# A change to a kernel

A Trainium2 kernel in raw Bass. Each change is traced through the code before it is run; then its result is given, and at the end why.

## The inputs

From the reference program:

~~~python
kernel_name = 'mk_vit_tower_d2_tok_img1024_r4_e45bf7'
~~~

The reference program's inputs, by name, type and shape:

~~~text
x: float32 [32, 3, 96, 96]
L0_tok_W_lin: float32 [256, 768]
L0_tok_b_lin: float32 [256]
L0_tok_class_token: float32 [1, 1, 256]
L0_tok_position_embeddings: float32 [1, 37, 256]
L0_attn_wq: float32 [16, 64, 256]
L0_attn_wk: float32 [16, 64, 256]
L0_attn_wv: float32 [16, 64, 256]
L0_attn_wo: float32 [256, 1024]
L0_ffn_w1: float32 [256, 1024]
L0_ffn_b1: float32 [1024]
L0_ffn_w2: float32 [1024, 256]
L0_ffn_b2: float32 [256]
L1_attn_Wq: float32 [256, 1024]
L1_attn_Wk: float32 [256, 1024]
L1_attn_Wv: float32 [256, 1024]
L1_attn_Wo: float32 [1024, 256]
L1_attn_bo: float32 [256]
L1_ffn_gate_weight: float32 [8, 256]
L1_ffn_w1: float32 [8, 1024, 256]
L1_ffn_b1: float32 [8, 1024]
L1_ffn_w2: float32 [8, 256, 1024]
L1_ffn_b2: float32 [8, 256]
~~~

## The kernel

This version passes the check below. Parts that the changes do not touch are left out, as marked.

~~~python
from contextlib import ExitStack
import concourse.bass as bass
from concourse import mybir
F32 = mybir.dt.float32
F32R = mybir.dt.float32r
BF16 = mybir.dt.bfloat16
I32 = mybir.dt.int32
ALU = mybir.AluOpType
ACT = mybir.ActivationFunctionType
AX_X = mybir.AxisListType.X
P = 128
B, C, IMG, PATCH = 32, 3, 96, 16
SIDE = IMG // PATCH
TOK = SIDE * SIDE + 1
D = 256
KD = D // P
KF = C * PATCH * PATCH // P
HEADS, DH = 16, 64
HD = HEADS * DH
KO = HD // P
FF = 1024
KH = FF // P
E = 8
TOPK = 4 * 256 * 6
NLOG = B * TOK * E
GI = 3
GW = GI * TOK + 1
NG = -(-B // GI)
NTOK = [min(GI, B - g * GI) * TOK for g in range(NG)]
T = (NG - 1) * GW + NTOK[-1]
VLAG = 2
LAG = 3
GC = 3
CW = GC * GW
NC = -(-NG // GC)
CHUNKS = [(c * CW, min(CW, T - c * CW)) for c in range(NC)]
MW = 2 * -(-T // (2 * NC))
MCHUNKS = [(c * MW, min(MW, T - c * MW)) for c in range(NC)]
GROUPS = [list(range(c * GC, min((c + 1) * GC, NG))) for c in range(NC)]
QH = 4
NQ = HEADS // QH
QUADS = [(c, g, t) for c in range(NC) for g in GROUPS[c] for t in range(NQ)]
EPS = 1e-5
UNIT = 256.0
MAGIC = 1.5 * 2.0 ** 23
KNOT = 64.0
MAGIC_KNOT = MAGIC * KNOT
BL = 32
BIG = 3.4028234663852886e38
S_POS = 0
S_CLS = S_POS + KD * TOK
S_BLIN = S_CLS + KD
S_BO = S_BLIN + KD
# ... lines 54 to 57 left out
S_GATE = S_B2M + KD * E
S_END = S_GATE + KD * E
SPLITS = 4
NP = KH * NC // 2
PIECE = KD * 1024
WSLOTS = 4
def vit_tower(nc, x, w_lin, weights, small, ident_in, mask_in, b1_in, out):
    with ExitStack() as ctx:
        def sb(name, shape, dt=F32):
            return ctx.enter_context(nc.sbuf_tensor(name, shape, dt))
        def sem(name):
            return ctx.enter_context(nc.semaphore(name))
# ... lines 70 to 74 left out
        work = sb("work", [P, HEADS, CW])
        vbuf = sb("vbuf", [P, 2, HD])
        probs = sb("probs", [P, 4, QH * GW])
        probsT = sb("probsT", [P, 2, QH * GW])
# ... lines 79 to 89 left out
        identb = sb("identb", [P, P], BF16)
        maskb = sb("maskb", [P, 2, QH, GW], BF16)
# ... lines 92 to 94 left out
        c_knot0 = sb("c_knot0", [P, 1])
        c_knot1 = sb("c_knot1", [P, 1])
        negmax = sb("negmax", [P, 4 * QH])
        maxes = sb("maxes", [P, 4 * QH])
        sums = sb("sums", [P, 4 * QH])
        rsum = sb("rsum", [P, 4 * QH])
        count = sb("count", [P, 2])
# ... lines 102 to 110 left out
        bank = {n: ctx.enter_context(nc.psum_tensor(n, [P, 512], F32))
                for n in ("D0", "D1", "S0", "S1", "T0", "T1", "O0", "O1")}
        BD = [bank["D0"], bank["D1"]]
        BS = [bank["S0"], bank["S1"]]
        BT = [bank["T0"], bank["T1"]]
        BO = [bank["O0"], bank["O1"]]
        BH = BD + BS
        small_in = sem("small_in")
        mats_in = sem("mats_in")
        raw_in = [sem("raw_in0"), sem("raw_in1")]
        patch_in = [sem(f"patch_in{n}") for n in range(NC - 1)]
# ... lines 122 to 140 left out
        qk_act = [sem(f"qk_act{n}") for n in range(2)]
# ... lines 142 to 144 left out
        s_mm = [sem(f"s_mm{n}") for n in range(2)]
        s_max = [sem(f"s_max{n}") for n in range(2)]
        s_exp = [sem(f"s_exp{n}") for n in range(2)]
# ... lines 148 to 150 left out
        t_dve = [sem(f"t_dve{n}") for n in range(2)]
        o_mm = [sem(f"o_mm{n}") for n in range(2)]
        o_high = [sem(f"o_high{n}") for n in range(2)]
        o_low = [sem(f"o_low{n}") for n in range(2)]
# ... lines 155 to 188 left out
        FIRST_W = 1 + NC
        NSTART = FIRST_W + 1
        NPIECE = FIRST_W + len(weights)
        def piece_split(i):
            return (start_split, i + 1) if i < NSTART else (pool_split, i - NSTART + 1)
        def piece_place(i):
            if i == 0:
                return [wslot[:, WSLOTS - 1, k, 0:KF * D] for k in range(2)]
            if i < FIRST_W:
                c = i - 1
                return [hid[:, c % 2, k, 0:KF * CHUNKS[c][1]] for k in range(2)]
            return [wslot[:, (i - FIRST_W) % WSLOTS, k, :] for k in range(2)]
        def piece_raw(i):
            if 2 <= i <= 3:
                n = KF * CW
                return work[:, :, :].rearrange("p m n -> p (m n)")[:, (i - 2) * n:(i - 2) * n + piece_size(i)]
            if i == 4:
                return vbuf[:, :, :].rearrange("p s n -> p (s n)")[:, 0:piece_size(i)]
            return raw[:, (i if i < 2 else i - 3) % 2, 0:piece_size(i)]
        def landed(eng, i):
            if 2 <= i <= 4:
                eng.wait_ge(patch_in[i - 2], 16)
            else:
                k = i if i < 2 else i - 3
                eng.wait_ge(raw_in[k % 2], 16 * (k // 2 + 1))
        def piece_size(i):
            return KF * D if i == 0 else KF * CHUNKS[i - 1][1] if i < FIRST_W else PIECE
# ... lines 216 to 226 left out
        W_QKVO = [0, 6]
        W_FF, W_MOE = 4, 10
        def weight(j, k, width):
            return wslot[:, j % WSLOTS, k, :].rearrange("p (a n) -> p a n", n=width)
        def wait_weight(eng, j):
            eng.wait_ge(*piece_split(FIRST_W + j))
        def heads(t):
            return [2 * QH * (t // 2) + t % 2 + 2 * i for i in range(QH)]
        def cols(g):
            return slice(g * GW, g * GW + NTOK[g])
# ... lines 237 to 246 left out
        def ff_rows(p, k):
            c, m = 2 * p // KH, 2 * p % KH
            return hid[:, c % 2, k, :].rearrange("p (m n) -> p m n", n=CW)[:, m:m + 2, 0:CHUNKS[c][1]]
        def moe_add(pool, e, c, dc):
            a, w = MCHUNKS[c]
            j = (e * NC + c) * KD + dc
            pool.wait_ge(m_y, j + 1)
            if j >= KD * NC:
                pool.wait_ge(h_moe, j - KD * NC + 1)
            nc.gpsimd.tensor_tensor(h[:, dc, a:a + w], h[:, dc, a:a + w], moe_y(j)[:, 0:w],
                                    ALU.add).then_inc(h_moe, 1)
        def moe_first(pool, j):
            c, dc = j // KD, j % KD
            a, w = MCHUNKS[c]
            pool.wait_ge(gb_act, c + 1)
            pool.wait_ge(m_y, j + 1)
            y = moe_y0(j)[:, 0:w]
            nc.gpsimd.tensor_tensor(y, y, moe_gate(0, c)[:, 0:w], ALU.mult).then_inc(y0_gated, 1)
            pool.wait_ge(y0_gated, j + 1)
            nc.gpsimd.tensor_tensor(h[:, dc, a:a + w], h[:, dc, a:a + w], y, ALU.add).then_inc(h_moe, 1)
        def moe_y0(j):
            return vbuf[:, j // 3, j % 3 * CW:(j % 3 + 1) * CW] if j < 6 else probs[:, j - 6, 0:CW]
        def moe_g(s):
            return work[:, s % 4, :]
        def moe_y(j):
            return work[:, 4 + j % 4, :]
        def moe_gate(e, c):
            return work[:, 8 + (e % 2) * NC + c, :]
        def heads_out(k, c, t, a, nt):
            m = QH * (t // 2)
            return hid[:, c % 2, k, :].rearrange("p (m n) -> p m n", n=CW)[:, m:m + QH, a:a + nt]
        def out_pair(pair, nt):
            return BO[pair % 2][:, 0:QH * GW].rearrange("p (m n) -> p m n", n=GW)[:, :, 0:nt]
        def quads(c):
            mine = [q for q in range(len(QUADS)) if QUADS[q][0] == c]
            tail = LAG + VLAG
            n = 2 * KO // tail
            steps = [(q, None, ()) for q in mine]
            for k in range(tail):
                ms = range(k * n, (k + 1) * n if k < tail - 1 else 2 * KO) if c + 1 < NC else ()
                steps.append((mine[-1] + 1 + k, k, ms))
            return mine, steps
        def qk_sides(l, c):
            if c == 0:
                sides = [(2 * l, i) for i in range(2 - l, NC)]
                return {5 * k: v for k, v in enumerate(sides)}, {5 * k + 4: v for k, v in enumerate(sides)}
            if c == 1:
                return {}, {}
            return {2 * KO - 4: (2 * l + 1, c - 2)}, {2 * KO - 1: (2 * l + 1, c - 2)}
        block = ctx.enter_context(nc.Block())
        @block.sync
        def _(sp):
            for i in range(NPIECE):
# ... lines 300 to 311 left out
                if 0 < i < FIRST_W:
                    dst = dst.rearrange("p (k n) -> p k n", k=KF)
                sp.dma_start(dst, src).then_inc(patch_in[i - 2] if 2 <= i <= 4 else raw_in[(i if i < 2 else i - 3) % 2], 16)
                if i == 1:
                    sp.dma_start(prm[:, :], small).then_inc(small_in, 16)
# ... lines 317 to 334 left out
            def split(i):
                pool.wait_ge(high_ready, i + 1)
                high, low = piece_place(i)
                nc.gpsimd.tensor_tensor(low, piece_raw(i), high.bitcast(F32), ALU.subtract).then_inc(pool_split, 1)
            def split_part(i, k):
                pool.wait_ge(high_ready, i + 1)
                high, low = piece_place(i)
                sl = slice(k * PIECE // SPLITS, (k + 1) * PIECE // SPLITS)
                nc.gpsimd.tensor_tensor(low[:, sl], piece_raw(i)[:, sl], high.bitcast(F32)[:, sl],
                                        ALU.subtract).then_inc(pool_split if k == SPLITS - 1 else pool_part, 1)
# ... lines 345 to 393 left out
        def _(pe):
            def hidden(slot, kk, a, w):
                return [hid[:, slot, k, kk * CW + a:kk * CW + a + w] for k in range(2)]
            def normed(kk, sl):
                return [xn[:, k, kk, sl] for k in range(2)]
# ... lines 399 to 409 left out
            NORMED = [h_set, h_attn[0], h_ff, h_attn[1]]
            def mean(n, c):
                a, w = CHUNKS[c]
                pe.wait_ge(NORMED[n], KD * (c + 1))
                if c >= 1:
                    pe.wait_ge(ln_xc[n], c)
                for k in range(KD):
                    mm = pe.matmul(BT[0][:, 0:w], mean_w[:, :], h[:, k, a:a + w],
                                   start=(k == 0), stop=(k == KD - 1))
                mm.then_inc(ln_mean[n], 1)
            def variance(n, c):
                a, w = CHUNKS[c]
                pe.wait_ge(ln_sq[n], c + 1)
                if c >= 1:
                    pe.wait_ge(ln_out[n], c)
                for k in range(KD):
                    mm = pe.matmul(BT[1][:, 0:w], mean_w[:, :], sq[:, k, 0:w],
                                   start=(k == 0), stop=(k == KD - 1))
                mm.then_inc(ln_var[n], 1)
            def attention(l, n):
                q_w, k_w, v_w, o_w = (W_QKVO[l] + i for i in range(4))
                def project_qk(c, ms):
                    if not ms:
                        return
                    a, w = CHUNKS[c]
                    means, variances = qk_sides(l, c)
                    if 0 in ms:
                        pe.wait_ge(ln_out[n], c + 1)
                    for m in ms:
                        j = 2 * KO * c + m
                        wj = (q_w, k_w)[m // KO]
                        if c == 0 and m % KO == 0:
                            wait_weight(pe, wj)
                        if m >= 4:
                            pe.wait_ge(qk_act[l], j - 3)
                        elif m < 2 and c >= 1:
                            pe.wait_ge((v_act, v_dve)[m][l], GROUPS[c - 1][-1] + 1)
                        elif c >= 1:
                            pe.wait_ge(s_exp[l], QH * (quads(c - 1)[0][-1] + m - 2))
                        elif m < 2 and l == 0:
                            pe.wait_ge(h_set, KD * (NC - 1) + m + 1)
                        elif l == 1 and c == 0:
                            pe.wait_ge(ff_t, KH * NC - 3 + m)
                        mc = m % KO
                        split_products(pe, BH[m % 4][:, 0:w],
                                       lambda i: [weight(wj, k, HD)[:, i, mc * P:(mc + 1) * P] for k in range(2)],
                                       lambda i: normed(i, slice(a, a + w)), KD, qk_mm[l])
                        if m in means:
                            if c >= 1:
                                pe.wait_ge(t_dve[l], quads(c - 1)[0][-1] + 1)
                            mean(*means[m])
                        if m in variances:
                            variance(*variances[m])
                def project_v(g):
                    if g == 0:
                        wait_weight(pe, v_w)
                    c = g // GC
                    for half in range(2):
                        if g == 0:
                            pe.wait_ge(qk_act[l], 2 * KO - 3 + half)
                        elif g % GC == 0:
                            pe.wait_ge(h_attn[l], KD * (c - 1) + half + 1)
                        else:
                            pe.wait_ge((v_act, v_dve)[half][l], g)
                        split_products(pe, BD[half][0:NTOK[g], :],
                                       lambda i: normed(i, cols(g)),
                                       lambda i: [weight(v_w, k, HD)[:, i, half * 512:(half + 1) * 512]
                                                  for k in range(2)], KD, v_mm[l])
                def scores(q):
                    c, g, t = QUADS[q]
                    nt, a = NTOK[g], g * GW - CHUNKS[c][0]
                    if q == 0:
                        pe.wait_ge(masks, 2)
                        pe.wait_ge(mats_in, 64)
                    if t == 0 and g % GC == 0:
                        pe.wait_ge(qk_act[l], 2 * KO * (c + 1))
                    if q >= 2:
                        pe.wait_ge(s_exp[l], QH * (q - 1))
                    bank4 = BS[q % 2][0:nt, 0:QH * GW].rearrange("p (h n) -> p h n", h=QH)[:, :, 0:nt]
                    pe.matmul(bank4, identb[0:nt, 0:nt], maskb[0:nt, l, :, 0:nt], start=True, stop=False,
                              skip_group_check=True)
                    r = DH * (t % 2)
                    for i, hd in enumerate(heads(t)):
                        mm = pe.matmul(BS[q % 2][0:nt, i * GW:i * GW + nt],
                                       work[r:r + DH, hd // 2, a:a + nt], work[r:r + DH, KO + hd // 2, a:a + nt],
                                       start=False, stop=(i == QH - 1), skip_group_check=True)
                    mm.then_inc(s_mm[l], 1)
                def transposes(q):
                    c, g, t = QUADS[q]
                    nt = NTOK[g]
                    pe.wait_ge(p_norm[l], q + 1)
                    if t == 0 and g % GC == 0 and qk_sides(l, c)[0]:
                        norm, chunk = list(qk_sides(l, c)[0].values())[-1]
                        pe.wait_ge(ln_out[norm], chunk + 1)
                    if q >= 2:
                        pe.wait_ge(t_dve[l], q - 1)
                    for i in range(QH):
                        mm = pe.transpose(BT[q % 2][0:nt, i * GW:i * GW + nt],
                                          probs[0:nt, q % 4, i * GW:i * GW + nt], ident[0:nt, 0:nt])
                    mm.then_inc(t_mm[l], 1)
                def values(q):
                    c, g, t = QUADS[q]
                    nt = NTOK[g]
                    pe.wait_ge(t_dve[l], q + 1)
                    if t == 0:
                        pe.wait_ge(v_act[l], g + 1)
                        pe.wait_ge(v_dve[l], g + 1)
                    if q >= 4:
                        pe.wait_ge(o_low[l], q // 2 - 1)
                    r = DH * (t % 2)
                    for i, hd in enumerate(heads(t)):
                        mm = pe.matmul(BO[q // 2 % 2][r:r + DH, i * GW:i * GW + nt],
                                       vbuf[0:nt, g % 2, hd * DH:(hd + 1) * DH],
                                       probsT[0:nt, q % 2, i * GW:i * GW + nt], start=True, stop=True,
                                       skip_group_check=True)
                    mm.then_inc(o_mm[l], 1)
                def project_out(c):
                    a, w = CHUNKS[c]
                    if c == 0:
                        wait_weight(pe, o_w)
                    pe.wait_ge(o_low[l], NQ // 2 * (GROUPS[c][-1] + 1))
                    for dc in range(KD):
                        if c + 1 < NC:
                            pe.wait_ge(qk_act[l], 2 * KO * (c + 2) - 3 + dc)
                        else:
                            pe.wait_ge((v_act, v_dve)[dc][l], NG)
                        split_products(pe, BD[dc][:, 0:w],
                                       lambda i: [weight(o_w, k, D)[:, i, dc * P:(dc + 1) * P] for k in range(2)],
                                       lambda i: hidden(c % 2, i, 0, w), KO, out_mm[l])
                project_qk(0, range(2 * KO))
                project_v(0)
                for c in range(NC):
                    mine, steps = quads(c)
                    for q, k, ms in steps:
                        project_qk(c + 1, ms)
                        if q in mine:
                            scores(q)
                            if q % NQ == 0 and q > 0:
                                project_v(q // NQ)
                        if q - LAG in mine:
                            transposes(q - LAG)
                        if q - LAG - VLAG in mine:
                            values(q - LAG - VLAG)
                    if c == NC - 1:
                        pe.wait_ge(t_dve[l], len(QUADS))
                        mean(2 * l + 1, NC - 2)
                    project_out(c)
# ... lines 557 to 611 left out
            def router():
                pe.wait_ge(params, 5)
                for g in range(NG):
                    pe.wait_ge(ln_out[3], g // GC + 1)
                    split_products(pe, BO[0][0:NTOK[g], g * E:(g + 1) * E],
                                   lambda i: normed(i, cols(g)),
                                   lambda i: [gateR[:, k, i * E:(i + 1) * E] for k in range(2)], KD,
                                   log_mm)
            def sum_counts(i):
                pe.wait_ge(cnt_ready, i + 1)
                pe.matmul(BT[1][:, 0:1], mean_w[:, :], count[:, i % 2:i % 2 + 1], start=True,
                          stop=True).then_inc(cnt_mm, 1)
# ... lines 624 to 690 left out
        def _(act):
            def high_part(i):
                landed(act, i)
                if place_free(i):
                    act.wait_ge(*place_free(i))
                nc.scalar.activation(piece_place(i)[0], piece_raw(i), ACT.Copy).then_inc(high_ready, 1)
# ... lines 697 to 700 left out
            def square(n, c):
                w = CHUNKS[c][1]
                act.wait_ge(ln_xc[n], c + 1)
                if c >= 1:
                    act.wait_ge(ln_var[n], c)
                nc.scalar.activation(sq[:, :, 0:w], xc[:, :, 0:w], ACT.Square).then_inc(ln_sq[n], 1)
            def inv_root(n, c):
                w = CHUNKS[c][1]
                act.wait_ge(ln_var[n], c + 1)
                if c >= 1:
                    act.wait_ge(ln_out[n], c)
                nc.scalar.activation(rt[:, 0:w], BT[1][:, 0:w], ACT.Ln,
                                     bias=c_eps[:, 0:1]).then_inc(ln_ln[n], 1)
                act.wait_ge(ln_ln[n], c + 1)
                nc.scalar.activation(rs[:, 0:w], rt[:, 0:w], ACT.Exp, scale=-0.5).then_inc(ln_rs[n], 1)
            def attention(l):
                def move_q(c, ms):
                    if not ms:
                        return
                    w = CHUNKS[c][1]
                    means, variances = qk_sides(l, c)
                    for m in ms:
                        act.wait_ge(qk_mm[l], 2 * KO * c + m + 1)
                        nc.scalar.activation(work[:, m, 0:w], BH[m % 4][:, 0:w], ACT.Copy).then_inc(qk_act[l], 1)
                        if l == 0 and c == 0 and m == 7:
                            high_part(FIRST_W + 3)
                        if m - 1 in means:
                            square(*means[m - 1])
                        if c == 0 and m in variances:
                            inv_root(*variances[m])
                def move_v(g):
                    act.wait_ge(v_mm[l], 2 * g + 1)
                    if g >= 2:
                        act.wait_ge(o_mm[l], NQ * (g - 1))
                    nc.scalar.activation(vbuf[0:NTOK[g], g % 2, 0:512], BD[0][0:NTOK[g], :],
                                         ACT.Copy).then_inc(v_act[l], 1)
                def exps(q):
                    c, g, t = QUADS[q]
                    nt = NTOK[g]
                    act.wait_ge(s_max[l], q + 1)
                    if q >= 4:
                        act.wait_ge(t_mm[l], q - 3)
                    for i in range(QH):
                        k = QH * (q % 4) + i
                        nc.scalar.activation(probs[0:nt, q % 4, i * GW:i * GW + nt],
                                             BS[q % 2][0:nt, i * GW:i * GW + nt], ACT.Exp,
                                             bias=negmax[0:nt, k:k + 1], scale=DH ** -0.5,
                                             accum_out=sums[0:nt, k:k + 1]).then_inc(s_exp[l], 1)
                def high_out(pair):
                    c, g, t = QUADS[2 * pair]
                    nt, a = NTOK[g], g * GW - CHUNKS[c][0]
                    act.wait_ge(o_mm[l], 2 * pair + 2)
                    if c >= 2:
                        act.wait_ge(out_mm[l], KD * (c - 1))
                    nc.scalar.activation(heads_out(0, c, t, a, nt), out_pair(pair, nt),
                                         ACT.Copy).then_inc(o_high[l], 1)
                move_q(0, range(2 * KO))
                move_v(0)
                for c in range(NC):
                    mine, steps = quads(c)
                    if c == NC - 1:
                        high_part(FIRST_W + W_QKVO[l] + 4)
                        high_part(FIRST_W + W_QKVO[l] + 5)
                    for q, k, ms in steps:
                        move_q(c + 1, ms)
                        if q in mine:
                            exps(q)
                            if q % NQ == 0 and q > 0:
                                move_v(q // NQ)
                        if q - LAG - VLAG in mine and (q - LAG - VLAG) % 2:
                            high_out((q - LAG - VLAG) // 2)
                    if c + 1 < NC:
                        for side in qk_sides(l, c + 1)[1].values():
                            inv_root(*side)
                square(2 * l + 1, NC - 2)
# ... lines 776 to 783 left out
            def ff_load(s):
                v = ff_bufs(s // 2)[0][:, s % 2, :]
                act.wait_ge(ff1_mm, s + 1)
                if s // 2 >= 3:
                    act.wait_ge(ff_z, s // 2 - 2)
                nc.scalar.activation(v, BH[s % 4][:, 0:CHUNKS[s // KH][1]], ACT.Identity,
                                     bias=c_magic[:, 0:1], scale=UNIT).then_inc(ff_t, 1)
            def ff_distance(p):
                v, a, y1, y0 = ff_bufs(p)
                act.wait_ge(ff_t, 2 * p + 2)
                if p >= 3:
                    act.wait_ge(ff_q, p - 2)
                nc.scalar.activation(a, v, ACT.Abs, bias=c_magic[:, 1:2]).then_inc(ff_abs, 1)
            def ff_knots(p):
                v, a, y1, y0 = ff_bufs(p)
                act.wait_ge(ff_knot, p + 1)
                if p >= 3:
                    act.wait_ge(ff_hid, 2 * (p - 2))
                nc.scalar.activation(y0, y1, ACT.Gelu, bias=c_knot0[:, 0:1], scale=-1.0 / UNIT).then_inc(ff_y0, 1)
                act.wait_ge(ff_frac, p + 1)
                act.wait_ge(ff_y0, p + 1)
                nc.scalar.activation(y1, y1, ACT.Gelu, bias=c_knot1[:, 0:1], scale=-1.0 / UNIT).then_inc(ff_y1, 1)
            def ff_high(p):
                c = 2 * p // KH
                act.wait_ge(ff_z, p + 1)
                if c >= 2:
                    act.wait_ge(ff2_mm, KD * (c - 1))
                nc.scalar.activation(ff_rows(p, 0), ff_bufs(p)[3], ACT.Identity,
                                     bias=c_magic[:, 1:2]).then_inc(ff_hi, 1)
# ... lines 813 to 835 left out
            def spread(e):
                for c, (a, w) in enumerate(MCHUNKS):
                    j = e * NC + c
                    act.wait_ge(gb_mm, j + 1)
                    if e >= 2:
                        act.wait_ge(m_y, KD * ((e - 2) * NC + c + 1))
                    nc.scalar.activation(moe_gate(e, c)[:, 0:w], BT[j % 2][:, 0:w], ACT.Copy).then_inc(gb_act, 1)
# ... lines 843 to 861 left out
        def _(dve):
            done = [0]
            def tick(ins):
                done[0] += 1
                ins.then_inc(dve_line, 1)
                return done[0]
            def link(ins):
                dve.wait_ge(dve_line, tick(ins))
# ... lines 870 to 882 left out
            def low_part(i):
                dve.wait_ge(high_ready, i + 1)
                high, low = piece_place(i)
                nc.vector.tensor_tensor(low, piece_raw(i), high.bitcast(F32), ALU.subtract).then_inc(start_split, 1)
# ... lines 887 to 897 left out
            def center(n, c):
                a, w = CHUNKS[c]
                dve.wait_ge(ln_mean[n], c + 1)
                if c >= 1:
                    dve.wait_ge(ln_out[n], c)
                elif n >= 1:
                    dve.wait_ge(ln_out[n - 1], NC)
                mean = BT[0][:, 0:w].rearrange("p (a n) -> p a n", a=1).to_broadcast([P, KD, w])
                nc.vector.tensor_tensor(xc[:, :, 0:w], h[:, :, a:a + w], mean,
                                        ALU.subtract).then_inc(ln_xc[n], 1)
            def finish(n, c):
                a, w = CHUNKS[c]
                dve.wait_ge(ln_rs[n], c + 1)
                r, t = rs[:, 0:w], rt[:, 0:w]
                link(nc.vector.tensor_tensor(t, r, r, ALU.mult))
                link(nc.vector.scalar_tensor_tensor(t, BT[1][:, 0:w], EPS, t, ALU.add, ALU.mult))
                link(nc.vector.tensor_scalar(t, t, -0.5, 1.5, ALU.mult, ALU.add))
                link(nc.vector.tensor_tensor(r, t, r, ALU.mult))
                x2 = xc[:, :, 0:w]
                rb = rs[:, 0:w].rearrange("p (a n) -> p a n", a=1).to_broadcast([P, KD, w])
                link(nc.vector.tensor_tensor(x2, x2, rb, ALU.mult))
                link(nc.vector.tensor_copy(xn[:, 0, :, a:a + w], x2))
                nc.vector.tensor_tensor(xn[:, 1, :, a:a + w], x2, xn[:, 0, :, a:a + w].bitcast(F32),
                                        ALU.subtract).then_inc(ln_out[n], 1)
# ... lines 922 to 931 left out
            def prepare():
                dve.wait_ge(mats_in, 64)
                nc.vector.tensor_copy(identb[:, :], ident[:, :]).then_inc(masks, 1)
                for l in range(2):
                    for i in range(QH):
                        ins = nc.vector.tensor_copy(maskb[:, l, i, :], maskf[:, l, :])
                ins.then_inc(masks, 1)
                dve.wait_ge(emb_mm, KD * NC)
                nc.vector.memset(
                    hid[:, :, :, :].rearrange("p s k (m n) -> p (s k m) n", n=GW)[:, :, GW - 1:GW].bitcast(F32), 0.0)
                dve.wait_ge(consts, 8)
                for row in (0, BL):
                    nc.vector.tensor_copy(b1r[row:row + 1, :], b1row[row:row + 1, :]).then_inc(b1_ready, 1)
                dve.wait_ge(b1_ready, 2)
                low = b1r[BL:BL + 1, :]
                nc.vector.tensor_tensor(low, b1row[BL:BL + 1, :], low.bitcast(F32), ALU.subtract).then_inc(b1_ready, 1)
            def attention(l):
                def move_v(g):
                    dve.wait_ge(v_mm[l], 2 * g + 2)
                    if g >= 2:
                        dve.wait_ge(o_mm[l], NQ * (g - 1))
                    nc.vector.tensor_copy(vbuf[0:NTOK[g], g % 2, 512:HD], BD[1][0:NTOK[g], :]).then_inc(v_dve[l], 1)
                def row_max(q):
                    c, g, t = QUADS[q]
                    nt = NTOK[g]
                    dve.wait_ge(s_mm[l], q + 1)
                    k = QH * (q % 4)
                    link(nc.vector.tensor_reduce(
                        maxes[0:nt, k:k + QH],
                        BS[q % 2][0:nt, 0:QH * GW].rearrange("p (h n) -> p h n", h=QH)[:, :, 0:nt], AX_X, ALU.max))
                    nc.vector.tensor_scalar(negmax[0:nt, k:k + QH], maxes[0:nt, k:k + QH], -DH ** -0.5, None,
                                            ALU.mult).then_inc(s_max[l], 1)
                def invert_sums(q):
                    c, g, t = QUADS[q]
                    nt, k = NTOK[g], QH * (q % 4)
                    dve.wait_ge(s_exp[l], QH * (q + 1))
                    nc.vector.reciprocal(rsum[0:nt, k:k + QH], sums[0:nt, k:k + QH]).then_inc(s_inv[l], 1)
                def move_t(q):
                    c, g, t = QUADS[q]
                    nt = NTOK[g]
                    dve.wait_ge(t_mm[l], q + 1)
                    if q >= 2:
                        dve.wait_ge(o_mm[l], q - 1)
                    nc.vector.tensor_copy(
                        probsT[0:nt, q % 2, :].rearrange("p (h n) -> p h n", h=QH)[:, :, 0:nt],
                        BT[q % 2][0:nt, 0:QH * GW].rearrange("p (h n) -> p h n", h=QH)[:, :, 0:nt],
                    ).then_inc(t_dve[l], 1)
                def low_out(pair):
                    c, g, t = QUADS[2 * pair]
                    nt, a = NTOK[g], g * GW - CHUNKS[c][0]
                    dve.wait_ge(o_high[l], pair + 1)
                    nc.vector.tensor_tensor(heads_out(1, c, t, a, nt), out_pair(pair, nt),
                                            heads_out(0, c, t, a, nt).bitcast(F32),
                                            ALU.subtract).then_inc(o_low[l], 1)
                def add_out(c):
                    a, w = CHUNKS[c]
                    for dc in range(KD):
                        dve.wait_ge(out_mm[l], KD * c + dc + 1)
                        if l == 0:
                            ins = nc.vector.tensor_tensor(h[:, dc, a:a + w], BD[dc][:, 0:w], h[:, dc, a:a + w],
                                                          ALU.add)
                        else:
                            ins = nc.vector.scalar_tensor_tensor(
                                h[:, dc, a:a + w], BD[dc][:, 0:w], prm[:, S_BO + dc:S_BO + dc + 1],
                                h[:, dc, a:a + w], ALU.add, ALU.add)
                        ins.then_inc(h_attn[l], 1)
# ... lines 998 to 1001 left out
                    prepare()
                move_v(0)
                for c in range(NC):
                    mine, steps = quads(c)
                    sides = list(qk_sides(l, c + 1)[0].values()) if c + 1 < NC else []
                    for q, k, ms in steps:
                        if q in mine:
                            row_max(q)
                        if q - LAG in mine:
                            move_t(q - LAG)
                        if q - 1 in mine:
                            invert_sums(q - 1)
                        if q in mine and q % NQ == 0 and q > 0:
                            move_v(q // NQ)
                        if sides and k == LAG + VLAG - 1:
                            center(*sides[0])
                        if q - LAG - VLAG in mine and (q - LAG - VLAG) % 2:
                            low_out((q - LAG - VLAG) // 2)
                    for side in sides:
                        finish(*side)
                    if c == NC - 1:
# ... lines 1023 to 1025 left out
            def ff_find(p):
# ... lines 1027 to 1032 left out
                nc.vector.scalar_tensor_tensor(a, kn, MAGIC_KNOT, a, ALU.subtract, ALU.subtract).then_inc(ff_frac, 1)
                nc.vector.tensor_scalar(v, v, MAGIC, None, ALU.max).then_inc(ff_pos, 1)
            def ff_interp(p):
                v, a, dy, y0 = ff_bufs(p)
                dve.wait_ge(ff_lin, p + 1)
                nc.vector.scalar_tensor_tensor(y0, y0, KNOT, a, ALU.mult, ALU.subtract).then_inc(ff_q, 1)
            def ff_round(p):
                v, a, dy, y0 = ff_bufs(p)
                dve.wait_ge(ff_q, p + 1)
                dve.wait_ge(ff_pos, p + 1)
                nc.vector.scalar_tensor_tensor(y0, y0, UNIT / KNOT, v, ALU.mult, ALU.add).then_inc(ff_z, 1)
            def ff_low(p):
                dve.wait_ge(ff_hi, p + 1)
                nc.vector.scalar_tensor_tensor(ff_rows(p, 1), ff_bufs(p)[3], MAGIC, ff_rows(p, 0).bitcast(F32),
                                               ALU.subtract, ALU.subtract).then_inc(ff_hid, 2)
# ... lines 1048 to 1078 left out
            attention(1)
            finish(3, 2)
            center(3, 3)
            dve.wait_ge(o_mm[1], len(QUADS))
            for t, value in ((logits, BIG), (keys, BIG), (gates, 0.0)):
                last = tick(nc.vector.memset(t, value))
            dve.wait_ge(dve_line, last)
            full = (NG - 1) * E
            def start_search():
                dve.wait_ge(log_mm, NG)
                link(nc.vector.tensor_copy(logits[0:NTOK[0], 0:full], BO[0][0:NTOK[0], 0:full]))
                link(nc.vector.tensor_copy(logits[0:NTOK[-1], full:], BO[0][0:NTOK[-1], full:NG * E]))
                link(nc.vector.memset(found[:, :], 0))
# ... lines 1092 to 1137 left out
            def moe_out(e, c):
                for dc in range(KD):
                    moe_out1(e, c, dc)
# ... lines 1141 to 1178 left out
    def rows(a):
        k = a.shape[0] // P
        return a.reshape(k, P, -1).transpose(1, 0, 2).reshape(P, -1)
# ... lines 1182 to 1208 left out
def kernel(**inputs):
# ... lines 1210 to 1213 left out
    args = {n: nc.dram_tensor(n, a.shape, F32, kind="ExternalInput").ap() for n, a in arrays.items()}
    out = nc.dram_tensor("out", (P, KD, T), F32, kind="ExternalOutput").ap()
# ... lines 1216 to 1223 left out
~~~

## The check

Each version is built for the chip and then run in the instruction-level simulator with its race detector on. The run must end, and the outputs must be finite and agree with the reference within bounds. A version can fail by a data race, a semaphore race, a deadlock, NaN or inf, wrong values, a read of memory that it has not written, or a refusal by the build. The simulator fills memory that was never written with NaN and refuses most reads of bytes that still belong to an earlier tile. The race detector takes semaphore waits and drains, with what follows from them, as order. Queue order serves between TensorE's matmuls and transposes, except in the row-tile case below; on another engine it does not order a compute instruction's write after an earlier compute instruction's read, whatever the distance. It also counts as data races, when nothing orders them, two engines on one PSUM bank and 32-partition quadrant, reads included; two matmuls from different row tiles of one tiling mode into one bank and quadrant; and two Pool instructions in which different Q7 cores both read or both write the same 16 partitions, the cores being counted from each operand's start partition. A wait on an engine's compute instruction covers its earlier compute instructions. Most reads of SBUF or PSUM bytes last written under another tensor's name are refused, padding included.

## Change 1, to the kernel above

~~~diff
--- before.py
+++ after.py
@@ -28,8 +28,6 @@
 NG = -(-B // GI)
 NTOK = [min(GI, B - g * GI) * TOK for g in range(NG)]
 T = (NG - 1) * GW + NTOK[-1]
-VLAG = 2
-LAG = 3
 GC = 3
 CW = GC * GW
 NC = -(-NG // GC)
@@ -40,6 +38,9 @@
 QH = 4
 NQ = HEADS // QH
 QUADS = [(c, g, t) for c in range(NC) for g in GROUPS[c] for t in range(NQ)]
+NU = NQ // 2
+PAIRS = [(c, g, u) for c in range(NC) for g in GROUPS[c] for u in range(NU)]
+TAIL = 2
 EPS = 1e-5
 UNIT = 256.0
 MAGIC = 1.5 * 2.0 ** 23
@@ -95,7 +96,6 @@
         c_knot0 = sb("c_knot0", [P, 1])
         c_knot1 = sb("c_knot1", [P, 1])
         negmax = sb("negmax", [P, 4 * QH])
-        maxes = sb("maxes", [P, 4 * QH])
         sums = sb("sums", [P, 4 * QH])
         rsum = sb("rsum", [P, 4 * QH])
         count = sb("count", [P, 2])
@@ -115,6 +115,7 @@
         BT = [bank["T0"], bank["T1"]]
         BO = [bank["O0"], bank["O1"]]
         BH = BD + BS
+        BSCORE = BS + [BO[1]]
         small_in = sem("small_in")
         mats_in = sem("mats_in")
         raw_in = [sem("raw_in0"), sem("raw_in1")]
@@ -272,20 +273,20 @@
             return work[:, 4 + j % 4, :]
         def moe_gate(e, c):
             return work[:, 8 + (e % 2) * NC + c, :]
-        def heads_out(k, c, t, a, nt):
-            m = QH * (t // 2)
+        def heads_out(k, c, u, a, nt):
+            m = QH * u
             return hid[:, c % 2, k, :].rearrange("p (m n) -> p m n", n=CW)[:, m:m + QH, a:a + nt]
-        def out_pair(pair, nt):
-            return BO[pair % 2][:, 0:QH * GW].rearrange("p (m n) -> p m n", n=GW)[:, :, 0:nt]
-        def quads(c):
-            mine = [q for q in range(len(QUADS)) if QUADS[q][0] == c]
-            tail = LAG + VLAG
-            n = 2 * KO // tail
-            steps = [(q, None, ()) for q in mine]
-            for k in range(tail):
-                ms = range(k * n, (k + 1) * n if k < tail - 1 else 2 * KO) if c + 1 < NC else ()
-                steps.append((mine[-1] + 1 + k, k, ms))
+        def out_pair(nt):
+            return BO[0][:, 0:QH * GW].rearrange("p (m n) -> p m n", n=GW)[:, :, 0:nt]
+        def pairs(c):
+            mine = [u for u in range(len(PAIRS)) if PAIRS[u][0] == c]
+            n = 2 * KO // TAIL
+            steps = [(u, ()) for u in mine]
+            for k in range(TAIL):
+                steps.append((mine[-1] + 1 + k, range(k * n, (k + 1) * n) if c + 1 < NC else ()))
             return mine, steps
+        def score_bank(q):
+            return BSCORE[q % 3]
         def qk_sides(l, c):
             if c == 0:
                 sides = [(2 * l, i) for i in range(2 - l, NC)]
@@ -445,7 +446,7 @@
                         elif m < 2 and c >= 1:
                             pe.wait_ge((v_act, v_dve)[m][l], GROUPS[c - 1][-1] + 1)
                         elif c >= 1:
-                            pe.wait_ge(s_exp[l], QH * (quads(c - 1)[0][-1] + m - 2))
+                            pe.wait_ge(s_exp[l], QH * (2 * pairs(c - 1)[0][-1] + m - 2))
                         elif m < 2 and l == 0:
                             pe.wait_ge(h_set, KD * (NC - 1) + m + 1)
                         elif l == 1 and c == 0:
@@ -456,7 +457,7 @@
                                        lambda i: normed(i, slice(a, a + w)), KD, qk_mm[l])
                         if m in means:
                             if c >= 1:
-                                pe.wait_ge(t_dve[l], quads(c - 1)[0][-1] + 1)
+                                pe.wait_ge(t_dve[l], 2 * pairs(c - 1)[0][-1] + 2)
                             mean(*means[m])
                         if m in variances:
                             variance(*variances[m])
@@ -475,24 +476,27 @@
                                        lambda i: normed(i, cols(g)),
                                        lambda i: [weight(v_w, k, HD)[:, i, half * 512:(half + 1) * 512]
                                                   for k in range(2)], KD, v_mm[l])
-                def scores(q):
-                    c, g, t = QUADS[q]
+                def scores(u):
+                    c, g, half = PAIRS[u]
                     nt, a = NTOK[g], g * GW - CHUNKS[c][0]
-                    if q == 0:
+                    if u == 0:
                         pe.wait_ge(masks, 2)
                         pe.wait_ge(mats_in, 64)
-                    if t == 0 and g % GC == 0:
+                    if half == 0 and g % GC == 0:
                         pe.wait_ge(qk_act[l], 2 * KO * (c + 1))
-                    if q >= 2:
-                        pe.wait_ge(s_exp[l], QH * (q - 1))
-                    bank4 = BS[q % 2][0:nt, 0:QH * GW].rearrange("p (h n) -> p h n", h=QH)[:, :, 0:nt]
-                    pe.matmul(bank4, identb[0:nt, 0:nt], maskb[0:nt, l, :, 0:nt], start=True, stop=False,
-                              skip_group_check=True)
-                    r = DH * (t % 2)
-                    for i, hd in enumerate(heads(t)):
-                        mm = pe.matmul(BS[q % 2][0:nt, i * GW:i * GW + nt],
-                                       work[r:r + DH, hd // 2, a:a + nt], work[r:r + DH, KO + hd // 2, a:a + nt],
-                                       start=False, stop=(i == QH - 1), skip_group_check=True)
+                    if u >= 1:
+                        pe.wait_ge(s_exp[l], QH * (2 * u - 1))
+                    for r in range(2):
+                        bank4 = score_bank(2 * u + r)[0:nt, 0:QH * GW].rearrange("p (h n) -> p h n", h=QH)[:, :, 0:nt]
+                        pe.matmul(bank4, identb[0:nt, 0:nt], maskb[0:nt, l, :, 0:nt], start=True, stop=False,
+                                  skip_group_check=True)
+                    for i in range(QH):
+                        for r in range(2):
+                            m = QH * half + i
+                            rows = slice(r * DH, (r + 1) * DH)
+                            mm = pe.matmul(score_bank(2 * u + r)[0:nt, i * GW:i * GW + nt],
+                                           work[rows, m, a:a + nt], work[rows, KO + m, a:a + nt],
+                                           start=False, stop=(i == QH - 1), skip_group_check=True)
                     mm.then_inc(s_mm[l], 1)
                 def transposes(q):
                     c, g, t = QUADS[q]
@@ -507,27 +511,28 @@
                         mm = pe.transpose(BT[q % 2][0:nt, i * GW:i * GW + nt],
                                           probs[0:nt, q % 4, i * GW:i * GW + nt], ident[0:nt, 0:nt])
                     mm.then_inc(t_mm[l], 1)
-                def values(q):
-                    c, g, t = QUADS[q]
+                def values(u):
+                    c, g, half = PAIRS[u]
                     nt = NTOK[g]
-                    pe.wait_ge(t_dve[l], q + 1)
-                    if t == 0:
+                    pe.wait_ge(t_dve[l], 2 * u + 2)
+                    if half == 0:
                         pe.wait_ge(v_act[l], g + 1)
                         pe.wait_ge(v_dve[l], g + 1)
-                    if q >= 4:
-                        pe.wait_ge(o_low[l], q // 2 - 1)
-                    r = DH * (t % 2)
-                    for i, hd in enumerate(heads(t)):
-                        mm = pe.matmul(BO[q // 2 % 2][r:r + DH, i * GW:i * GW + nt],
-                                       vbuf[0:nt, g % 2, hd * DH:(hd + 1) * DH],
-                                       probsT[0:nt, q % 2, i * GW:i * GW + nt], start=True, stop=True,
-                                       skip_group_check=True)
+                    if u >= 1:
+                        pe.wait_ge(o_low[l], u)
+                    for i in range(QH):
+                        for r in range(2):
+                            hd = 2 * (QH * half + i) + r
+                            mm = pe.matmul(BO[0][r * DH:(r + 1) * DH, i * GW:i * GW + nt],
+                                           vbuf[0:nt, g % 2, hd * DH:(hd + 1) * DH],
+                                           probsT[0:nt, r, i * GW:i * GW + nt], start=True, stop=True,
+                                           skip_group_check=True)
                     mm.then_inc(o_mm[l], 1)
                 def project_out(c):
                     a, w = CHUNKS[c]
                     if c == 0:
                         wait_weight(pe, o_w)
-                    pe.wait_ge(o_low[l], NQ // 2 * (GROUPS[c][-1] + 1))
+                    pe.wait_ge(o_low[l], NU * (GROUPS[c][-1] + 1))
                     for dc in range(KD):
                         if c + 1 < NC:
                             pe.wait_ge(qk_act[l], 2 * KO * (c + 2) - 3 + dc)
@@ -539,17 +544,18 @@
                 project_qk(0, range(2 * KO))
                 project_v(0)
                 for c in range(NC):
-                    mine, steps = quads(c)
-                    for q, k, ms in steps:
+                    mine, steps = pairs(c)
+                    for u, ms in steps:
                         project_qk(c + 1, ms)
-                        if q in mine:
-                            scores(q)
-                            if q % NQ == 0 and q > 0:
-                                project_v(q // NQ)
-                        if q - LAG in mine:
-                            transposes(q - LAG)
-                        if q - LAG - VLAG in mine:
-                            values(q - LAG - VLAG)
+                        if u in mine:
+                            scores(u)
+                        if u - 2 in mine:
+                            values(u - 2)
+                        if u in mine and u % NU == 0 and u > 0:
+                            project_v(u // NU)
+                        if u - 1 in mine:
+                            transposes(2 * (u - 1))
+                            transposes(2 * (u - 1) + 1)
                     if c == NC - 1:
                         pe.wait_ge(t_dve[l], len(QUADS))
                         mean(2 * l + 1, NC - 2)
@@ -721,7 +727,8 @@
                     means, variances = qk_sides(l, c)
                     for m in ms:
                         act.wait_ge(qk_mm[l], 2 * KO * c + m + 1)
-                        nc.scalar.activation(work[:, m, 0:w], BH[m % 4][:, 0:w], ACT.Copy).then_inc(qk_act[l], 1)
+                        nc.scalar.activation(work[:, m, 0:w], BH[m % 4][:, 0:w], ACT.Copy,
+                                             scale=DH ** -0.5 if m < KO else 1.0).then_inc(qk_act[l], 1)
                         if l == 0 and c == 0 and m == 7:
                             high_part(FIRST_W + 3)
                         if m - 1 in means:
@@ -731,7 +738,7 @@
                 def move_v(g):
                     act.wait_ge(v_mm[l], 2 * g + 1)
                     if g >= 2:
-                        act.wait_ge(o_mm[l], NQ * (g - 1))
+                        act.wait_ge(o_mm[l], NU * (g - 1))
                     nc.scalar.activation(vbuf[0:NTOK[g], g % 2, 0:512], BD[0][0:NTOK[g], :],
                                          ACT.Copy).then_inc(v_act[l], 1)
                 def exps(q):
@@ -743,32 +750,34 @@
                     for i in range(QH):
                         k = QH * (q % 4) + i
                         nc.scalar.activation(probs[0:nt, q % 4, i * GW:i * GW + nt],
-                                             BS[q % 2][0:nt, i * GW:i * GW + nt], ACT.Exp,
-                                             bias=negmax[0:nt, k:k + 1], scale=DH ** -0.5,
+                                             score_bank(q)[0:nt, i * GW:i * GW + nt], ACT.Exp,
+                                             bias=negmax[0:nt, k:k + 1],
                                              accum_out=sums[0:nt, k:k + 1]).then_inc(s_exp[l], 1)
-                def high_out(pair):
-                    c, g, t = QUADS[2 * pair]
+                def high_out(u):
+                    c, g, half = PAIRS[u]
                     nt, a = NTOK[g], g * GW - CHUNKS[c][0]
-                    act.wait_ge(o_mm[l], 2 * pair + 2)
+                    act.wait_ge(o_mm[l], u + 1)
                     if c >= 2:
                         act.wait_ge(out_mm[l], KD * (c - 1))
-                    nc.scalar.activation(heads_out(0, c, t, a, nt), out_pair(pair, nt),
+                    nc.scalar.activation(heads_out(0, c, half, a, nt), out_pair(nt),
                                          ACT.Copy).then_inc(o_high[l], 1)
                 move_q(0, range(2 * KO))
                 move_v(0)
                 for c in range(NC):
-                    mine, steps = quads(c)
+                    mine, steps = pairs(c)
                     if c == NC - 1:
                         high_part(FIRST_W + W_QKVO[l] + 4)
                         high_part(FIRST_W + W_QKVO[l] + 5)
-                    for q, k, ms in steps:
+                    for u, ms in steps:
                         move_q(c + 1, ms)
-                        if q in mine:
-                            exps(q)
-                            if q % NQ == 0 and q > 0:
-                                move_v(q // NQ)
-                        if q - LAG - VLAG in mine and (q - LAG - VLAG) % 2:
-                            high_out((q - LAG - VLAG) // 2)
+                        if u in mine:
+                            exps(2 * u)
+                        if u - 2 in mine:
+                            high_out(u - 2)
+                        if u in mine:
+                            exps(2 * u + 1)
+                            if u % NU == 0 and u > 0:
+                                move_v(u // NU)
                     if c + 1 < NC:
                         for side in qk_sides(l, c + 1)[1].values():
                             inv_root(*side)
@@ -949,18 +958,17 @@
                 def move_v(g):
                     dve.wait_ge(v_mm[l], 2 * g + 2)
                     if g >= 2:
-                        dve.wait_ge(o_mm[l], NQ * (g - 1))
+                        dve.wait_ge(o_mm[l], NU * (g - 1))
                     nc.vector.tensor_copy(vbuf[0:NTOK[g], g % 2, 512:HD], BD[1][0:NTOK[g], :]).then_inc(v_dve[l], 1)
                 def row_max(q):
                     c, g, t = QUADS[q]
                     nt = NTOK[g]
-                    dve.wait_ge(s_mm[l], q + 1)
+                    dve.wait_ge(s_mm[l], q // 2 + 1)
                     k = QH * (q % 4)
-                    link(nc.vector.tensor_reduce(
-                        maxes[0:nt, k:k + QH],
-                        BS[q % 2][0:nt, 0:QH * GW].rearrange("p (h n) -> p h n", h=QH)[:, :, 0:nt], AX_X, ALU.max))
-                    nc.vector.tensor_scalar(negmax[0:nt, k:k + QH], maxes[0:nt, k:k + QH], -DH ** -0.5, None,
-                                            ALU.mult).then_inc(s_max[l], 1)
+                    nc.vector.tensor_reduce(
+                        negmax[0:nt, k:k + QH],
+                        score_bank(q)[0:nt, 0:QH * GW].rearrange("p (h n) -> p h n", h=QH)[:, :, 0:nt], AX_X, ALU.max,
+                        negate=True).then_inc(s_max[l], 1)
                 def invert_sums(q):
                     c, g, t = QUADS[q]
                     nt, k = NTOK[g], QH * (q % 4)
@@ -971,17 +979,17 @@
                     nt = NTOK[g]
                     dve.wait_ge(t_mm[l], q + 1)
                     if q >= 2:
-                        dve.wait_ge(o_mm[l], q - 1)
+                        dve.wait_ge(o_mm[l], q // 2)
                     nc.vector.tensor_copy(
                         probsT[0:nt, q % 2, :].rearrange("p (h n) -> p h n", h=QH)[:, :, 0:nt],
                         BT[q % 2][0:nt, 0:QH * GW].rearrange("p (h n) -> p h n", h=QH)[:, :, 0:nt],
                     ).then_inc(t_dve[l], 1)
-                def low_out(pair):
-                    c, g, t = QUADS[2 * pair]
+                def low_out(u):
+                    c, g, half = PAIRS[u]
                     nt, a = NTOK[g], g * GW - CHUNKS[c][0]
-                    dve.wait_ge(o_high[l], pair + 1)
-                    nc.vector.tensor_tensor(heads_out(1, c, t, a, nt), out_pair(pair, nt),
-                                            heads_out(0, c, t, a, nt).bitcast(F32),
+                    dve.wait_ge(o_high[l], u + 1)
+                    nc.vector.tensor_tensor(heads_out(1, c, half, a, nt), out_pair(nt),
+                                            heads_out(0, c, half, a, nt).bitcast(F32),
                                             ALU.subtract).then_inc(o_low[l], 1)
                 def add_out(c):
                     a, w = CHUNKS[c]
@@ -1002,21 +1010,25 @@
                     prepare()
                 move_v(0)
                 for c in range(NC):
-                    mine, steps = quads(c)
+                    mine, steps = pairs(c)
                     sides = list(qk_sides(l, c + 1)[0].values()) if c + 1 < NC else []
-                    for q, k, ms in steps:
-                        if q in mine:
-                            row_max(q)
-                        if q - LAG in mine:
-                            move_t(q - LAG)
-                        if q - 1 in mine:
-                            invert_sums(q - 1)
-                        if q in mine and q % NQ == 0 and q > 0:
-                            move_v(q // NQ)
-                        if sides and k == LAG + VLAG - 1:
+                    for u, ms in steps:
+                        if u in mine:
+                            row_max(2 * u)
+                            row_max(2 * u + 1)
+                            invert_sums(2 * u)
+                        if u - 1 in mine:
+                            move_t(2 * (u - 1))
+                        if sides and u == mine[-1] + TAIL:
                             center(*sides[0])
-                        if q - LAG - VLAG in mine and (q - LAG - VLAG) % 2:
-                            low_out((q - LAG - VLAG) // 2)
+                        if u - 2 in mine:
+                            low_out(u - 2)
+                        if u - 1 in mine:
+                            move_t(2 * (u - 1) + 1)
+                        if u in mine:
+                            invert_sums(2 * u + 1)
+                            if u % NU == 0 and u > 0:
+                                move_v(u // NU)
                     for side in sides:
                         finish(*side)
                     if c == NC - 1:
@@ -1079,7 +1091,7 @@
             attention(1)
             finish(3, 2)
             center(3, 3)
-            dve.wait_ge(o_mm[1], len(QUADS))
+            dve.wait_ge(o_mm[1], len(PAIRS))
             for t, value in ((logits, BIG), (keys, BIG), (gates, 0.0)):
                 last = tick(nc.vector.memset(t, value))
             dve.wait_ge(dve_line, last)
~~~

### Trace

1. The diff in order:
- VLAG and LAG go. NU=2, PAIRS (22 entries) and TAIL=2 arrive.
- SBUF `maxes` goes. BSCORE = S0, S1, O1.
- `heads_out` takes half u. `out_pair` is always O0. `pairs` replaces `quads`. `score_bank(q)` is q%3.
- project_qk: two thresholds, on s_exp and t_dve, are rewritten.
- scores: two quads per call, one s_mm increment, the s_exp wait moved.
- values: both halves r into O0, one o_mm increment, an o_low wait. project_out waits NU per group.
- PE loop is reordered.
- ACT: q copies are scaled by 0.125, exps lose the scale, high_out and move_v are recounted, the loop is reordered.
- DVE: row_max writes negmax with `negate=True`; the move_t and move_v counts and the loop change; the final o_mm wait becomes 22.

2. Sizes. TOK=37, GW=112, NG=11, NTOK is 111 ten times and then 74, NC=4. Chunks hold 3,3,3,2 groups, so pairs 0-5, 6-11, 12-17, 18-21. Quad q=2u+r. Heads: `hd = 2 * (QH * half + i) + r` equals `heads(t)` for t=2*half+r, and hd//2 is `m`. The index mapping is preserved.

3. Do score banks get overwritten early? scores(u) writes quads 2u and 2u+1, whose banks last held 2u-3 and 2u-2. `pe.wait_ge(s_exp[l], QH * (2 * u - 1))` covers exps through 2u-2. u=1: q2 takes O1 (fresh), q3 takes S0 after q0, wait 4. u=7: q14 takes O1 after q11, wait 52 (through q12). u=21: q42, q43 after q39, q40, wait 164 (through q40). row_max reads precede exps through s_max. Closed.

4. Row tiles. S0 now receives r=0 (q0) and later r=1 (q3), where before each bank kept one r. Inside one call, r=0 and r=1 alternate between two different banks. Across calls, q0's matmuls reach q3's by s_mm, s_max, s_exp and the PE wait, so the order is a semaphore chain. The mask matmul with `start=True` spans nt rows in its own bank, and clears only that bank's bits. No collision.

5. The project_qk thresholds for S0 and S1. For c=1 the last pair is 5. m=2 waits 4*10, so quads 0-9 are done; S0's last quad is 9. m=3 waits 44, so quad 10 is done; S1's last quad is 10. Quad 11 sits in O1. For c=2: q21 (21%3=0), q22 (1). For c=3: q33, q34. All match because chunks 0 to 2 have 12 quads each.

6. O1's other users. In layer 0, qk m=0,1 wait h_set up to 8, so embedding results are evacuated whichever bank held them. In layer 1, `mean(2, 3)` at m=10 waits h_ff 8 before scores can see qk_act 16. After attention, project_out(3) waits o_low 22; values(21) depends on t_dve 44, hence on p_norm and on every exp. Later PE writers of O1 therefore follow its last read.

7. O0 single buffered. values(u) waits `o_low >= u`, which is low_out(u-1); low_out follows o_high, so ACT and DVE never read it together. r=0 and r=1 write partitions 0-63 and 64-127, different quadrants, with K rows in the same row tile; each matmul is start and stop. `out_pair` reads all 128 partitions, all written, columns 0:nt. Closed.

8. probsT and BT. move_t(q) waits o_mm>=q//2: q=2 and 3 wait for values(0), which read both slots. values(u) waits t_dve 2u+2. transposes(q) still wait t_dve q-1. The mean at m=12 in tail step 13 waits t_dve 24, both BT banks read out. Chunk 2's first transposes wait ln_out. Closed.

9. Small buffers, four slots. negmax of q is rewritten after s_mm of pair u, which followed exps through 2u-2, beyond q-4 (2u-4 or 2u-3). sums: exps(q) waits t_mm q-3, which follows p_norm(q-4), hence the reciprocal's read (normalise is left out, but transposes depend on p_norm as before). Removing the `link` on maxes is sound since no second DVE instruction now reads the maximum.

10. vbuf: move_v(2) waits o_mm 2, values 0 and 1 (group 0). move_v(10) waits 18, groups 0-8. Right.

11. Deadlock, first trips.
- u=0: scores; row_max 0,1; exps 0,1; reciprocals.
- u=1: scores wait 4; transposes 0,1 wait p_norm.
- u=2: scores wait s_exp 12; values(0) needs t_dve 2, given in DVE step 1; project_v(1); transposes 2,3. ACT: exps(4) needs t_mm 1, high_out(0) needs o_mm 1, exps(5), move_v(1). DVE: row_max, invert(4), move_t(2), low_out(0), move_t(3), invert(5), move_v(1).

In general, high_out(u-2) needs values(u-2), which needs move_t(2u-3) from DVE step u-1; that needs transposes from PE step u-1. Every dependency points to an earlier step or earlier work in the same step.

12. Tail. Step 6: project_qk(1, 0..7) needs v_act and v_dve 3 (step 4) and s_exp 40/44; exps(11) needs t_mm 8, given in PE step 4. ACT does move_q first, then high_out(4). Step 7: m=8..15, values(5), low_out(5). project_out(0) waits o_low 6: reached. Does center block low_out in step 13? center waits for the mean at m=12, whose PE waits are t_dve 24 (DVE step 12) and h_attn 2 (chunk 0), neither needing low_out(11). ACT's square at m=13 waits for center. No cycle. The last chunk has empty ms, so the tail only drains pairs 20, 21.

13. project_v(3) waits h_attn 1; project_out(0) precedes it on PE. The printed lines do not show where add_out is called, and that part is unchanged.

14. Values. q scaled by 0.125 is exact, so scores equal the former scaled ones; bias is -max, exp scale 1. The mask used to be multiplied by 0.125 and now enters whole. Does this change results? For a mask of zero and large negatives, entries only become more negative, and exp stays 0. The mask's host values are not printed; its per-layer content is undecided, but its usage is cross-image blocking.

15. Operands. ACT Copy with a constant scale is legal arithmetic, since the Trainium skill's ScalarE page gives `func(scale * in + bias)` with immediate scale. tensor_reduce reads PSUM and writes fp32 SBUF; the Trainium skill does not say whether `negate` exists, and nothing printed speaks against it. The local `rows` in scores exists only inside that function.

16. hid: high_out writes columns a:a+nt, outside the memset pad; for c>=2 it waits out_mm. work: move_q(c+1) waits qk_mm, and that covers scores issued earlier on PE, since matmuls complete in program order.

17. Weighing: no fault was found. The riskiest new access is O1/S0 reuse under three-bank rotation, closed by `pe.wait_ge(s_exp[l], QH * (2 * u - 1))`. What remains is the unscaled mask, `negate`, and hidden waits on o_mm or s_mm. The forecast is a pass.

Verdict before the run: it passes the check (chance of passing: 86 in 100).

### Result

The version passed the check. It also gave the right result on a Trainium2 chip.

## Why change 1 passed

A near version deadlocked:

~~~text
DeadlockException: Deadlock detected!
simulate(): machine quiescent with 37 timeline(s) still parked — deadlock:
  core 0 I-11932: parked on SemWait { wait: SyncWait { sync_type: semaphore, id: 171, ant_name: Some("o_mm1"), wait_mode: sem_ge_imm, wait_value: Some(44), wait_reg: None }, receive_overhead_ns: 7 }
  core 0 I-432: parked on SemWait { wait: SyncWait { sync_type: semaphore, id: 107, ant_name: Some("high_ready"), wait_mode: sem_ge_imm, wait_value: Some(18), wait_reg: None }, receive_overhead_ns: 35 }
[cut]
~~~

From that version to this one:

~~~diff
--- before.py
+++ after.py
@@ -1092,5 +1092,5 @@
             finish(3, 2)
             center(3, 3)
-            dve.wait_ge(o_mm[1], len(QUADS))
+            dve.wait_ge(o_mm[1], len(PAIRS))
             for t, value in ((logits, BIG), (keys, BIG), (gates, 0.0)):
                 last = tick(nc.vector.memset(t, value))
~~~

`values(u)` now computes both halves of a pair and ends with one `mm.then_inc(o_mm[l], 1)`. `PAIRS` has 11 groups times `NU` = 2, or 22 entries, so `o_mm[1]` ends at 22; before, `values(q)` ran for 44 quads. Every wait on that count therefore had to be recounted. The easiest to miss stands far from attention, ahead of the `logits`, `keys` and `gates` memsets: `dve.wait_ge(o_mm[1], len(PAIRS))`. Its 22nd increment comes from `values(21)`.

The near version kept `len(QUADS)` there. Its message shows I-11932 parked on `o_mm1` with `wait_value: Some(44)`, a value that 22 increments never reach. In the kernel before the change 44 was right, because `values` ran once per quad. The park on `high_ready` 18 is likely downstream; the message does not link the two.

The other waits were recounted too: `NU * (g - 1)` in both `move_v`, `q // 2` in `move_t`, `u + 1` in `high_out`. The rule comes from the code and the message: a wait must not ask for more than its producers ever increment.

The three-bank score rotation holds by `pe.wait_ge(s_exp[l], QH * (2 * u - 1))`: at u=7 it is 52, exps through quad 12, the last user of S0 before q15. Removing that line was not run.

The trace in hindsight. The forecast was right. 

The counts that decided it are in steps 1, 8, 10 and 11: 22 pairs, `o_mm` at q//2, 18 for `move_v(10)`, and 1 for `high_out(0)`. The place where the near version broke was only listed in step 1 ("the final o_mm wait becomes 22"). No step set it against the 22 increments of `values`, and step 17 named the bank rotation as the riskiest access instead.

Step 13 rested on the unprinted call of `add_out`, step 14 on unprinted mask values, step 15 on `negate`, step 9 partly on the left-out normalise. The pass settles these for the tested inputs: the unscaled mask gives right values, and `negate=True` builds and works.

To carry over. When a change makes one increment stand for two former ones, list every wait on that semaphore, including those outside the rewritten functions, and compare each threshold with the new total.
